# A change to a kernel

A Trainium2 kernel in Tile for eight cores. Each change is traced through the code before it is run; then its result is given, and at the end why.

## The inputs

From the reference program:

~~~python
kernel_name = 'mk_decoder_preln_d1_seqx_r4_b667c4'
~~~

The reference program's inputs, by name, type and shape, before any split over the cores:

~~~text
x: bfloat16 [4, 512, 256]
ctx_1024: bfloat16 [4, 1601, 256]
L0_attn_Wz_f: bfloat16 [256, 256]
L0_attn_bz_f: bfloat16 [256]
L0_attn_Wh_f: bfloat16 [256, 256]
L0_attn_bh_f: bfloat16 [256]
L0_attn_Wz_b: bfloat16 [256, 256]
L0_attn_bz_b: bfloat16 [256]
L0_attn_Wh_b: bfloat16 [256, 256]
L0_attn_bh_b: bfloat16 [256]
L0_attn_W_out: bfloat16 [512, 256]
L0_attn_b_out: bfloat16 [256]
L0_xattn_Wq: bfloat16 [256, 256]
L0_xattn_Wk: bfloat16 [256, 256]
L0_xattn_Wv: bfloat16 [256, 256]
L0_ffn_Wq: bfloat16 [256, 512]
L0_ffn_bq: bfloat16 [512]
L0_ffn_bn_gamma: bfloat16 [64]
L0_ffn_bn_beta: bfloat16 [64]
L0_ffn_sub_key0: bfloat16 [32, 32]
L0_ffn_sub_key1: bfloat16 [32, 32]
L0_ffn_expert_down: bfloat16 [256, 256]
L0_ffn_expert_up: bfloat16 [256, 256]
~~~

## The kernel

This version passes the check below.

~~~python
import contextlib
import ml_dtypes
import numpy as np
import concourse.bass as bass
import concourse.tile as tile
from concourse import mybir
from concourse.kernels.custom_comms.operand import DstId, remote_transfer
from concourse.libnrt import (
    TRN2_NUM_CORES_PER_NODE,
    PhysicalAddress,
    get_dma_mask_from_physical,
    logical_to_physical_core_id,
)
F32 = mybir.dt.float32
BF = mybir.dt.bfloat16
AF = mybir.ActivationFunctionType
ALU = mybir.AluOpType
AX = mybir.AxisListType
NT = 1601
NB = 13
REM = NT - 12 * 128
LN2 = float(np.log(2.0))
GROUP = [list(range(8))]
def input_shard_spec():
    return {
        "x": (("core_a", "core_b"), None, None),
        "ctx_1024": (("core_a", "core_b"), None, None),
        "L0_attn_Wz_f": (None, "hbm"),
        "L0_attn_Wh_f": (None, "hbm"),
        "L0_attn_Wz_b": (None, "hbm"),
        "L0_attn_Wh_b": (None, "hbm"),
        "L0_attn_bz_f": ("hbm",),
        "L0_attn_bh_f": ("hbm",),
        "L0_attn_bz_b": ("hbm",),
        "L0_attn_bh_b": ("hbm",),
    }
def _consts():
    eye = np.eye(128, dtype=np.float32)
    bones = np.zeros((128, 4), np.float32)
    for g in range(4):
        bones[g * 32 : (g + 1) * 32, g] = 1.0
    cb = np.concatenate([eye, bones], axis=1)
    p = np.arange(128)
    fold = (p[:, None] % 64 == p[None, :] % 64).astype(np.float32) / 16.0
    return cb.astype(ml_dtypes.bfloat16), fold
def _arms(tc, engine=mybir.EngineType.Pool):
    for arm in tc.SwitchCoreId([engine], n=4 * TRN2_NUM_CORES_PER_NODE):
        base = arm.logical - arm.logical % 8
        here = base % TRN2_NUM_CORES_PER_NODE
        def peer(r, here=here, arm=arm):
            phys = logical_to_physical_core_id(here + r, arm.node_id_4, trn_type="TRN2")
            pa = PhysicalAddress.from_phys(phys)
            return DstId(rid=pa.rid, pnc=pa.pnc), get_dma_mask_from_physical(arm.pa.phys, phys)
        yield arm.logical % 8, peer
def kernel(tc, ins, outs):
    nc = tc.nc
    out = outs[0]
    pid = nc.partition_id()
    half = pid % 2
    cb_np, fold_np = _consts()
    cb_d = nc.inline_tensor(cb_np, name="cb_tab")
    fold_d = nc.inline_tensor(fold_np, name="fold_tab")
    V, S, P, T = nc.vector, nc.scalar, nc.gpsimd, nc.tensor
    with (
        tc.tile_pool(name="sb", bufs=1) as sb,
        tc.tile_pool(name="wk", bufs=2) as wk,
        tc.tile_pool(name="ps", bufs=4, space=bass.MemoryType.PSUM) as ps,
        tc.tile_pool(name="acc", bufs=4, space=bass.MemoryType.PSUM) as acc,
        contextlib.ExitStack() as stack,
    ):
        def pst(shape, dt=F32):
            return ps.tile(shape, dt, name="b", tag="b")
        def act(t):
            return acc.tile(t, F32, name="a", tag="a")
        hR = sb.tile([128, 2, 256], BF, name="hR")
        alls = sb.tile([128, 8, 2], F32, name="alls")
        every = sb.tile([128, 8, 2, 256], BF, name="every")
        cc = stack.enter_context(
            tc.collective(replica_groups=GROUP, shared_outs=[hR[:], alls[:], every[:]], sems=5)
        )
        stack.enter_context(tc.manual_schedule())
        def kp(ap):
            return ap.rearrange("(k p) e -> p k e", p=128)
        def row(ap):
            return ap.rearrange("(o d) -> o d", o=1)
        load = nc.sync.dma_start
        x = sb.tile([128, 4, 256], BF, name="x")
        for i in range(2):
            load(
                out=x[:, 2 * i : 2 * i + 2],
                in_=ins["x"][0, i * 256 : i * 256 + 256, :].rearrange("(n p) d -> p n d", p=128),
            )
        cbt = sb.tile([128, 132], BF, name="cbt")
        load(out=cbt[:], in_=cb_d[:])
        ident = cbt[:, 0:128]
        bones = cbt[:, 128:132]
        ctx = sb.tile([128, NB, 256], BF, name="ctx")
        c0 = ins["ctx_1024"][0]
        def load_ctx(i):
            load(
                out=ctx[:, 6 * i : 6 * i + 6, :],
                in_=c0[768 * i : 768 * i + 768, :].rearrange("(p n) d -> p n d", n=6),
            )
        load_ctx(0)
        Wz = sb.tile([128, 2, 2, 128], BF, name="Wz")
        Wh = sb.tile([128, 2, 2, 128], BF, name="Wh")
        for d, sfx in ((0, "f"), (1, "b")):
            for W, nm in ((Wz, "Wz"), (Wh, "Wh")):
                load(out=W[:, d], in_=kp(ins[f"L0_attn_{nm}_{sfx}"][:, :]))
        load_ctx(1)
        Wx = sb.tile([128, 3, 2, 256], BF, name="Wx")
        for i, nm in ((0, "Wq"), (1, "Wk")):
            load(out=Wx[:, i], in_=kp(ins[f"L0_xattn_{nm}"][:, :]))
        load(out=ctx[0:REM, 12, :], in_=c0[1536:NT, :])
        load(out=Wx[:, 2], in_=kp(ins["L0_xattn_Wv"][:, :]))
        Wo = sb.tile([128, 2, 2, 256], BF, name="Wo")
        wo4 = ins["L0_attn_W_out"][:, :].rearrange("(d h p) e -> h p d e", d=2, h=2)
        for k in range(2):
            src = half if k == 0 else 1 - half
            load(out=Wo[:, :, k, :], in_=wo4[bass.ds(src, 1)].rearrange("o p d e -> p (o d) e"))
        xo = sb.tile([128, 2, 256], BF, name="xo")
        load(out=xo[:], in_=ins["x"][0, bass.ds(half * 256, 256), :].rearrange("(n p) d -> p n d", p=128))
        keys = sb.tile([128, 32], BF, name="keys")
        for g in range(4):
            load(out=keys[g * 32 : g * 32 + 32, :], in_=ins[f"L0_ffn_sub_key{g % 2}"][:, :])
        Wf = sb.tile([128, 2, 512], BF, name="Wf")
        load(out=Wf[:], in_=kp(ins["L0_ffn_Wq"][:, :]))
        dn = sb.tile([128, 2, 256], BF, name="dn")
        load(out=dn[:], in_=kp(ins["L0_ffn_expert_down"][:, :]))
        up = sb.tile([128, 2, 256], BF, name="up")
        load(out=up[:], in_=kp(ins["L0_ffn_expert_up"][:, :]))
        fold = sb.tile([128, 128], F32, name="fold")
        load(out=fold[:], in_=fold_d[:])
        rows = sb.tile([4, 128], BF, name="rows")
        for i, nm in enumerate(("bz_f", "bz_b", "bh_f", "bh_b")):
            P.dma_start(out=rows[i : i + 1, :], in_=row(ins[f"L0_attn_{nm}"]))
        bo = sb.tile([1, 256], BF, name="bo")
        P.dma_start(out=bo[:], in_=row(ins["L0_attn_b_out"]))
        bq = sb.tile([1, 512], BF, name="bq")
        P.dma_start(out=bq[:], in_=row(ins["L0_ffn_bq"]))
        rows2 = sb.tile([2, 128], BF, name="rows2")
        wrm = sb.tile([128, 512], BF, name="wrm")
        V.memset(wrm[:], 0.0)
        ones = sb.tile([1, 256], BF, name="ones")
        V.memset(ones[:], 1.0)
        cst = sb.tile([128, 4], F32, name="cst")
        V.memset(cst[:, 0:1], 1e-5)
        V.memset(cst[:, 1:2], 0.0)
        V.memset(cst[:, 2:3], 10.0 * LN2)
        eps, zero, ln_half = cst[:, 0:1], cst[:, 1:2], cst[:, 2:3]
        kd = sb.tile([128, 128], BF, name="kd")
        Vp = sb.tile([128, NB, 257], BF, name="Vp")
        V.memset(kd[:], 0.0)
        V.memset(Vp[:, :, 256:257], 1.0)
        def rstd_of(dst, var):
            S.activation(dst, var, AF.Ln, bias=eps)
            S.activation(dst, dst, AF.Exp, bias=zero, scale=-0.5)
        def rnorm_of(dst, ss):
            S.activation(dst, ss, AF.Ln, bias=zero, scale=float(2**20))
            S.activation(dst, dst, AF.Exp, bias=ln_half, scale=-0.5)
        def mm(o, lhsT, rhs, start, stop):
            T.matmul(o, lhsT=lhsT, rhs=rhs, start=start, stop=stop)
        def warm(n):
            w = pst([128, 512])
            for _ in range(n):
                mm(w[:], wrm[:, 0:128], wrm[:], True, True)
        LNEXP = "natural_log_exp_and_others"
        S.preload_act_table_set(LNEXP)
        warm(9)
        st = sb.tile([128, 4, 6], F32, name="st1")
        mv = sb.tile([128, 4, 2], F32, name="mv1")
        rs = sb.tile([128, 4], F32, name="rs1")
        xn = sb.tile([128, 4, 256], BF, name="xn")
        xnT = sb.tile([128, 2, 512], BF, name="xnT")
        for i in range(2):
            for j in (2 * i, 2 * i + 1):
                V.bn_stats(st[:, j], x[:, j])
            for j in (2 * i, 2 * i + 1):
                V.bn_aggr(mv[:, j], st[:, j])
            rstd_of(rs[:, 2 * i : 2 * i + 2], mv[:, 2 * i : 2 * i + 2, 1])
        def norm1(j, eng):
            eng.tensor_scalar(xn[:, j], x[:, j], mv[:, j, 0:1], rs[:, j : j + 1], ALU.subtract, ALU.mult)
        xps = [pst([128, 2, 256], BF) for _ in range(2)]
        def tr1(j):
            for dh in range(2):
                T.transpose(
                    xps[j // 2][:, dh, (j % 2) * 128 : (j % 2) * 128 + 128], xn[:, j, dh * 128 : dh * 128 + 128], ident
                )
        norm1(0, V)
        norm1(1, V)
        norm1(3, P)
        norm1(2, V)
        for j in (0, 1, 2, 3):
            tr1(j)
        for i in range(2):
            V.tensor_copy(xnT[:, :, i * 256 : i * 256 + 256], xps[i][:])
        S.preload_act_table_set("sigmoid_and_others")
        pb = pst([128, 4])
        mm(pb[:], rows[:], ident[0:4, 0:4], True, True)
        bias = sb.tile([128, 4], F32, name="bias")
        bh5 = sb.tile([128, 2], F32, name="bh5")
        V.tensor_copy(bias[:], pb[:])
        V.tensor_scalar(bh5[:], pb[:, 2:4], 0.5, None, ALU.add)
        hT = sb.tile([128, 2, 512], BF, name="hT")
        pks, phs = [], []
        def proj(dr):
            pk, ph = act([128, 512]), act([128, 512])
            for W, p in ((Wz, pk), (Wh, ph)):
                for kt in range(2):
                    mm(p[:], W[:, dr, kt], xnT[:, kt], kt == 0, kt == 1)
            pks.append(pk)
            phs.append(ph)
        ctxT = sb.tile([128, 2, NB * 128], BF, name="ctxT")
        KpT = sb.tile([128, 2, NB * 128], BF, name="KpT")
        def pre_t(j0, jn, dh):
            pt = pst([128, 1024], BF)
            w = 0
            for j in range(jn):
                pr = REM if j0 + j == 12 else 128
                T.transpose(
                    pt[:, j * 128 : j * 128 + pr],
                    ctx[0:pr, j0 + j, dh * 128 : dh * 128 + 128],
                    ident[0:pr, 0:pr],
                )
                w += pr
            return ctxT[:, dh, j0 * 128 : j0 * 128 + w], pt[:, 0:w]
        proj(0)
        proj(1)
        cA = [pre_t(0, 6, dh) for dh in range(2)]
        for o, i in cA:
            V.tensor_copy(o, i)
        zs, sgs, as_, bs = [], [], [], []
        for dr in range(2):
            zs.append(wk.tile([128, 512], BF, name="z"))
            sgs.append(wk.tile([128, 512], BF, name="sg"))
            as_.append(wk.tile([128, 512], F32, name="a"))
            bs.append(wk.tile([128, 512], BF, name="b"))
        u = sb.tile([128, 512], BF, name="u")
        for dr in range(2):
            S.activation(zs[dr][:], pks[dr][:], AF.Sigmoid, bias=bias[:, dr : dr + 1])
            S.activation(sgs[dr][:], phs[dr][:], AF.Sigmoid, bias=bias[:, 2 + dr : 3 + dr])
            P.tensor_scalar(as_[dr][:], zs[dr][:], -1.0, 1.0, ALU.mult, ALU.add)
        S.activation(u[:], phs[1][:], AF.Identity, bias=bh5[:, 1:2])
        def send_h(dr):
            for r, peer in _arms(tc):
                dst, mask = peer(r ^ 1)
                o = (1 - r % 2) * 256
                cc.remote_dma_fused(
                    [
                        remote_transfer(
                            dst_ids=[dst], dma_engine_mask=mask, remote_sem=cc.sems[dr].sem,
                            src=hT[:, dr, o : o + 256], dst=hR[:, dr],
                        )
                    ]
                )
                cc.wait_inc(cc.sems[dr], bin(mask).count("1"), acquire=[hR[:, dr]])
        V.scalar_tensor_tensor(sgs[0][:], phs[0][:], bh5[:, 0:1], sgs[0][:], ALU.add, ALU.max)
        V.tensor_tensor(bs[0][:], zs[0][:], sgs[0][:], ALU.mult)
        V.tensor_tensor_scan(hT[:, 0], as_[0][:], bs[0][:], 0.0, ALU.mult, ALU.add)
        send_h(0)
        V.tensor_tensor(sgs[1][:], u[:], sgs[1][:], ALU.max)
        V.tensor_tensor(bs[1][:], zs[1][:], sgs[1][:], ALU.mult)
        V.tensor_tensor_scan(hT[:, 1], as_[1][:, ::-1], bs[1][:, ::-1], 0.0, ALU.mult, ALU.add)
        send_h(1)
        MT = sb.tile([128, 2, 256], BF, name="MT")
        pm = pst([128, 512])
        for dk in range(2):
            for e in range(2):
                mm(
                    pm[:, dk * 256 : dk * 256 + 256],
                    Wx[:, 1, e, dk * 128 : dk * 128 + 128], Wx[:, 0, e, :], e == 0, e == 1,
                )
        S.copy(MT[:].rearrange("p a b -> p (a b)"), pm[:])
        S.preload_act_table_set(LNEXP)
        for dh in range(2):
            o, i = pre_t(6, 7, dh)
            S.copy(o, i)
        WvT = sb.tile([128, 2, 256], BF, name="WvT")
        pv = pst([128, 2, 256], BF)
        for e in range(2):
            for d in range(2):
                T.transpose(pv[:, d, e * 128 : e * 128 + 128], Wx[:, 2, e, d * 128 : d * 128 + 128], ident)
        V.tensor_copy(WvT[:], pv[:])
        def pre_k(c, w, dq, eng):
            pk = pst([128, 512])
            for dk in range(2):
                mm(pk[:, 0:w], MT[:, dk, dq * 128 : dq * 128 + 128], ctxT[:, dk, c : c + w], dk == 0, dk == 1)
            eng(KpT[:, dq, c : c + w], pk[:, 0:w])
        def pre_v(j0, jn, eng):
            pv = pst([128, 2, 256])
            pr = REM if j0 == 12 else 128
            for j in range(jn):
                t = (j0 + j) * 128
                for d in range(2):
                    mm(pv[0:pr, j], ctxT[:, d, t : t + pr], WvT[:, d], d == 0, d == 1)
            eng(Vp[0:pr, j0 : j0 + jn, 0:256], pv[0:pr, 0:jn])
        pre_k(0, 512, 0, S.copy)
        pre_k(0, 512, 1, V.tensor_copy)
        pre_k(512, 512, 0, S.copy)
        pre_k(512, 512, 1, V.tensor_copy)
        pre_k(1024, 512, 0, S.copy)
        pre_k(1024, 512, 1, S.copy)
        px = act([128, 2, 256])
        for tb in range(2):
            o = px[:, tb]
            mm(o, ident, xo[:, tb], True, False)
            mm(o, ones[:, 0:128], bo[:], False, False)
            for dr in range(2):
                mm(o, hT[:, dr, bass.ds(half * 256 + tb * 128, 128)], Wo[:, dr, 0], False, False)
            for dr in range(2):
                mm(o, hR[:, dr, tb * 128 : tb * 128 + 128], Wo[:, dr, 1], False, dr == 1)
        for dq in range(2):
            pre_k(1536, REM, dq, S.copy)
        def ln_tiles(nm):
            return (
                sb.tile([128, 2, 6], F32, name="st" + nm),
                sb.tile([128, 2, 2], F32, name="mv" + nm),
                sb.tile([128, 2], F32, name="rs" + nm),
                sb.tile([128, 2, 256], BF, name="y" + nm),
                sb.tile([128, 2, 256], BF, name="T" + nm),
            )
        def ln_stats(L, src, tb):
            s, m, r, y, t = L
            V.bn_stats(s[:, tb], src[:, tb])
            V.bn_aggr(m[:, tb], s[:, tb])
            rstd_of(r[:, tb : tb + 1], m[:, tb, 1:2])
        def ln_apply(L, src, tb):
            s, m, r, y, t = L
            V.tensor_scalar(y[:, tb], src[:, tb], m[:, tb, 0:1], r[:, tb : tb + 1], ALU.subtract, ALU.mult)
            p = pst([128, 2, 128], BF)
            for d in range(2):
                T.transpose(p[:, d], y[:, tb, d * 128 : d * 128 + 128], ident)
            return p
        def ln_evict(L, p, tb):
            V.tensor_copy(L[4][:, :, tb * 128 : tb * 128 + 128], p[:])
        L2 = ln_tiles("2")
        ln_stats(L2, px, 0)
        ln_stats(L2, px, 1)
        pre_v(12, 1, S.copy)
        pre_v(0, 2, S.copy)
        p0 = ln_apply(L2, px, 0)
        p1 = ln_apply(L2, px, 1)
        ln_evict(L2, p0, 0)
        ln_evict(L2, p1, 1)
        qT = L2[4]
        PT = sb.tile([128, NB, 256], BF, name="PT")
        po = [act([128, 257]) for _ in range(2)]
        bl = [[12]] + [[j, j + 1] for j in range(0, 12, 2)]
        def dots(blk):
            pr = REM if blk[0] == 12 else 128
            pd = pst([128, 2, 256])
            for i, t in enumerate(blk):
                for d in range(2):
                    mm(pd[0:pr, i], KpT[:, d, t * 128 : t * 128 + pr], qT[:, d], d == 0, d == 1)
            S.activation(
                PT[0:pr, blk[0] : blk[0] + len(blk)], pd[0:pr, 0 : len(blk)], AF.Exp, bias=zero[0:pr], scale=1.0 / 16
            )
        def av(blk, s):
            pr = REM if blk[0] == 12 else 128
            for t in blk:
                mm(po[s][:], PT[0:pr, t, s * 128 : s * 128 + 128], Vp[0:pr, t], t == 12, t == 11)
        ksq = sb.tile([128, 32], F32, name="ksq")
        kss = sb.tile([128, 1], F32, name="kss")
        x2 = sb.tile([128, 2, 256], F32, name="x2")
        dots(bl[0])
        dots(bl[1])
        pre_v(2, 2, V.tensor_copy)
        dots(bl[2])
        pre_v(4, 2, V.tensor_copy)
        av(bl[0], 0)
        dots(bl[3])
        pre_v(6, 2, V.tensor_copy)
        av(bl[1], 0)
        V.tensor_copy(x2[:], px[:])
        dots(bl[4])
        pre_v(8, 2, V.tensor_copy)
        av(bl[2], 0)
        dots(bl[5])
        pre_v(10, 2, V.tensor_copy)
        av(bl[3], 0)
        dots(bl[6])
        for b in bl[4:]:
            av(b, 0)
        V.tensor_tensor(ksq[:], keys[:], keys[:], ALU.mult)
        V.reduce_sum(kss[:], ksq[:], axis=AX.X)
        V.tensor_scalar(kss[:], kss[:], 1e-24, None, ALU.max)
        rnorm_of(kss[:], kss[:])
        for g in range(4):
            s = slice(g * 32, g * 32 + 32)
            V.tensor_scalar(kd[s, s], keys[s, :], kss[s, :], None, ALU.mult)
        x3 = sb.tile([128, 2, 256], F32, name="x3")
        rz = sb.tile([128, 2], F32, name="rz")
        L3 = ln_tiles("3")
        hT3 = L3[4]
        def resid(s):
            V.reciprocal(rz[:, s : s + 1], po[s][:, 256:257])
            V.scalar_tensor_tensor(
                x3[:, s], po[s][:, 0:256], rz[:, s : s + 1], x2[:, s], ALU.mult, ALU.add
            )
            ln_stats(L3, x3, s)
        pqs, pes = [], []
        def queries(s):
            pq = act([128, 4, 128])
            ts = slice(s * 128, s * 128 + 128)
            for hp in range(4):
                mm(pq[:, hp], bq[:, hp * 128 : hp * 128 + 128], ones[:, 0:128], True, False)
                for d in range(2):
                    mm(pq[:, hp], Wf[:, d, hp * 128 : hp * 128 + 128], hT3[:, d, ts], False, d == 1)
            pqs.append(pq)
        def experts(s):
            pe = pst([128, 2, 128])
            ts = slice(s * 128, s * 128 + 128)
            for e in range(2):
                for d in range(2):
                    mm(pe[:, e], dnT[:, d, e * 128 : e * 128 + 128], hT3[:, d, ts], d == 0, d == 1)
            pes.append(pe)
        sq = sb.tile([128, 2, 6], F32, name="stq")
        e2 = sb.tile([128, 2], F32, name="e2")
        resid(0)
        av(bl[0], 1)
        av(bl[1], 1)
        av(bl[2], 1)
        KB = sb.tile([128, 128], BF, name="KB")
        dnT = sb.tile([128, 2, 256], BF, name="dnT")
        pkd = pst([128, 128], BF)
        T.transpose(pkd[:], kd[:], ident)
        pd = pst([128, 2, 256], BF)
        for e in range(2):
            for d in range(2):
                T.transpose(pd[:, d, e * 128 : e * 128 + 128], dn[:, e, d * 128 : d * 128 + 128], ident)
        for b in bl[3:]:
            av(b, 1)
        p0 = ln_apply(L3, x3, 0)
        ln_evict(L3, p0, 0)
        V.tensor_copy(KB[:], pkd[:])
        V.tensor_copy(dnT[:], pd[:])
        queries(0)
        resid(1)
        experts(0)
        V.bn_stats(sq[:, 0], pqs[0][:].rearrange("p a b -> p (a b)"))
        p1 = ln_apply(L3, x3, 1)
        ln_evict(L3, p1, 1)
        queries(1)
        V.bn_stats(sq[:, 1], pqs[1][:].rearrange("p a b -> p (a b)"))
        V.bn_aggr(e2[:], sq[:])
        V.scalar_tensor_tensor(e2[:, 1:2], e2[:, 0:1], e2[:, 0:1], e2[:, 1:2], ALU.mult, ALU.add)
        experts(1)
        for i, nm in enumerate(("bn_gamma", "bn_beta")):
            P.dma_start(
                out=rows2[i : i + 1, :].rearrange("o (k d) -> o k d", k=2),
                in_=row(ins[f"L0_ffn_{nm}"]).unsqueeze(1).broadcast_to([1, 2, 64]),
            )
        cc.remote_dma_broadcast_einops(alls[:], e2[:], remote_sem=cc.sems[2], repeat="R p f -> S p R f")
        cc.wait_inc(cc.sems[2], 16, acquire=[alls[:]])
        pg = pst([128, 2])
        mm(pg[:], rows2[:], ident[0:2, 0:2], True, True)
        gb = sb.tile([128, 3], F32, name="gb")
        V.tensor_copy(gb[:, 0:2], pg[:])
        V.tensor_scalar(gb[:, 2:3], pg[:, 0:1], -1.0, None, ALU.mult)
        G = sb.tile([128, 2, 256], BF, name="G")
        S.preload_act_table_set("gelu_and_others")
        for s in range(2):
            S.activation(G[:, :, s * 128 : s * 128 + 128], pes[s][:], AF.Gelu, bias=zero)
        S.preload_act_table_set(LNEXP)
        pf = pst([128, 8, 2])
        mm(pf[:].rearrange("p a b -> p (a b)"), fold[:], alls[:].rearrange("p a b -> p (a b)"), True, True)
        mb = sb.tile([128, 3], F32, name="mb")
        V.reduce_sum(mb[:, 0:2], pf[:].rearrange("p r f -> p f r"), axis=AX.X)
        V.scalar_tensor_tensor(mb[:, 2:3], mb[:, 0:1], mb[:, 0:1], mb[:, 1:2], ALU.mult, ALU.subtract)
        ab = sb.tile([128, 3], F32, name="ab")
        rb = sb.tile([128, 1], F32, name="rb")
        S.activation(rb[:], mb[:, 2:3], AF.Ln, bias=eps, scale=-1.0)
        S.activation(rb[:], rb[:], AF.Exp, bias=zero, scale=-0.5)
        V.tensor_tensor(ab[:, 2:3], rb[:], gb[:, 2:3], ALU.mult)
        V.tensor_tensor(ab[:, 0:1], rb[:], gb[:, 0:1], ALU.mult)
        V.scalar_tensor_tensor(ab[:, 1:2], mb[:, 0:1], ab[:, 2:3], gb[:, 1:2], ALU.mult, ALU.add)
        qh = sb.tile([128, 2, 4, 128], BF, name="qh")
        qs = sb.tile([128, 2, 4, 128], BF, name="qs")
        fl = "p a b -> p (a b)"
        V.tensor_scalar(
            qh[:, 0].rearrange(fl), pqs[0][:].rearrange(fl), ab[:, 0:1], ab[:, 1:2], ALU.mult, ALU.add
        )
        S.activation(qs[:, 0], pqs[0][:], AF.Square, bias=ab[:, 1:2], scale=ab[:, 0:1])
        S.activation(qh[:, 1], pqs[1][:], AF.Identity, bias=ab[:, 1:2], scale=ab[:, 0:1])
        scs, nns, s1s, rns, m8s = [], [], [], [], []
        def scores(tb):
            sc = act([128, 8, 2, 32])
            nn = pst([128, 16])
            for hp in range(4):
                mm(sc[:, 2 * hp : 2 * hp + 2].rearrange("p a b c -> p (a b c)"), qh[:, tb, hp], KB[:], True, True)
            for hp in range(4):
                mm(nn[:, hp * 4 : hp * 4 + 4], qs[:, tb, hp], bones, True, True)
            scs.append(sc)
            nns.append(nn)
            s1s.append(wk.tile([128, 8, 32], F32, name="s1"))
            rns.append(wk.tile([128, 8, 2], F32, name="rn"))
            m8s.append(wk.tile([128, 8, 2, 8], F32, name="m8"))
        def norms(tb):
            rnf = rns[tb][:].rearrange("p a b -> p (a b)")
            V.tensor_scalar(rnf, nns[tb][:], 1e-24, None, ALU.max)
            rnorm_of(rnf, rnf)
        def tops(tb, s):
            for h in range(8):
                V.max(m8s[tb][:, h, s], scs[tb][:, h, s])
        def bc(ap, n):
            return ap.unsqueeze(2).broadcast_to([128, 8, n])
        u1s, k1s, t4s, P1s = [], [], [], []
        for tb in range(2):
            u1s.append(wk.tile([128, 8, 32], F32, name="u1"))
            k1s.append(wk.tile([128, 8, 32], F32, name="k1"))
            t4s.append(wk.tile([128, 8, 3, 8], F32, name="t4"))
            P1s.append(wk.tile([128, 32, 8], BF, name="P1"))
        def side1(tb):
            u1, k1, rn, m8 = u1s[tb], k1s[tb], rns[tb], m8s[tb]
            P.tensor_tensor(u1[:], s1s[tb][:], bc(m8[:, :, 1, 0], 32), ALU.subtract)
            P.tensor_tensor(u1[:], u1[:], bc(rn[:, :, 1], 32), ALU.mult)
            V.tensor_tensor(k1[:], scs[tb][:, :, 1], bc(m8[:, :, 1, 3], 32), ALU.is_ge)
            S.activation(u1[:], u1[:], AF.Exp, bias=zero)
            P.tensor_tensor(P1s[tb][:].rearrange("p j h -> p h j"), k1[:], u1[:], ALU.mult)
        def side0(tb):
            sc, rn, m8, t4 = scs[tb], rns[tb], m8s[tb], t4s[tb]
            V.tensor_tensor(t4[:, :, 0:2], m8[:], m8[:, :, :, 0:1].broadcast_to([128, 8, 2, 8]), ALU.subtract)
            V.tensor_tensor(t4[:, :, 2], sc[:, :, 0, 0:8], bc(m8[:, :, 0, 0], 8), ALU.subtract)
            V.tensor_tensor(t4[:, :, 0:2], t4[:, :, 0:2], rn[:].unsqueeze(3).broadcast_to([128, 8, 2, 8]), ALU.mult)
            V.tensor_tensor(t4[:, :, 2], t4[:, :, 2], bc(rn[:, :, 0], 8), ALU.mult)
            S.activation(t4[:], t4[:], AF.Exp, bias=zero)
        pws = []
        def weights(tb):
            sc, m8, t4 = scs[tb], m8s[tb], t4s[tb]
            k0 = wk.tile([128, 8, 8], F32, name="k0")
            P0 = wk.tile([128, 8, 8], BF, name="P0")
            Z = wk.tile([128, 8, 2], F32, name="Z")
            R = wk.tile([128, 1], F32, name="R")
            V.tensor_tensor(k0[:], sc[:, :, 0, 0:8], bc(m8[:, :, 0, 3], 8), ALU.is_ge)
            V.reduce_sum(Z[:], t4[:, :, 0:2, 0:4], axis=AX.X)
            V.reciprocal(Z[:], Z[:])
            V.tensor_tensor(k0[:], k0[:], t4[:, :, 2], ALU.mult)
            V.tensor_tensor(k0[:], k0[:], bc(Z[:, :, 0], 8), ALU.mult)
            V.tensor_tensor(P0[:].rearrange("p i h -> p h i"), k0[:], bc(Z[:, :, 1], 8), ALU.mult)
            V.reduce_sum(R[:], k0[:].rearrange("p a b -> p (a b)"), axis=AX.X)
            V.tensor_scalar(R[:], R[:], -1.0, 8.0, ALU.mult, ALU.add)
            prod = wk.tile([128, 8, 32, 8], BF, name="prod")
            pw = pst([128, 2, 128])
            for e in range(2):
                es = slice(e * 4, e * 4 + 4)
                V.tensor_tensor(
                    prod[:, es],
                    P0[:, es].unsqueeze(2).broadcast_to([128, 4, 32, 8]),
                    P1s[tb][:].unsqueeze(1).broadcast_to([128, 4, 32, 8]),
                    ALU.mult,
                )
                if e == 1:
                    V.tensor_tensor(prod[:, 7, 31, 0:1], prod[:, 7, 31, 0:1], R[:], ALU.add)
                for h in range(8):
                    mm(pw[:, e], prod[:, es, :, h].rearrange("p a b -> p (a b)"), ident, h == 0, h == 7)
            pws.append(pw)
        yo = sb.tile([128, 2, 256], BF, name="yo")
        GW = sb.tile([128, 2, 256], BF, name="GW")
        def finish(tb):
            tbs = slice(tb * 128, tb * 128 + 128)
            py = pst([128, 256])
            for e in range(2):
                V.tensor_tensor(GW[:, e, tbs], G[:, e, tbs], pws[tb][:, e], ALU.mult)
                mm(py[:], GW[:, e, tbs], up[:, e], e == 0, e == 1)
            V.tensor_tensor(yo[:, tb], py[:], x3[:, tb], ALU.add)
            for r, peer in _arms(tc):
                if r != 0:
                    dst, mask = peer(0)
                    cc.remote_dma_fused(
                        [
                            remote_transfer(
                                dst_ids=[dst], dma_engine_mask=mask, remote_sem=cc.sems[3 + tb].sem,
                                src=yo[:, tb], dst=every[:, r, tb],
                            )
                        ]
                    )
                else:
                    n = sum(bin(peer(q)[1]).count("1") for q in range(1, 8))
                    cc.wait_inc(cc.sems[3 + tb], n, acquire=[every[:, :, tb]])
            def rows_of(k, b0, b1):
                o = k * 256 + tb * 128
                return out[b0:b1, o : o + 128, :].rearrange("b p d -> p b d")
            for r, _ in _arms(tc, mybir.EngineType.SP):
                if r == 0:
                    nc.sync.dma_start(out=rows_of(0, 0, 1), in_=yo[:, tb : tb + 1, :])
                    nc.sync.dma_start(out=rows_of(0, 1, 4), in_=every[:, 2::2, tb, :])
                    nc.sync.dma_start(out=rows_of(1, 0, 4), in_=every[:, 1::2, tb, :])
        scores(0)
        norms(0)
        S.copy(s1s[0][:], scs[0][:, :, 1, :])
        S.activation(qs[:, 1], pqs[1][:], AF.Square, bias=ab[:, 1:2], scale=ab[:, 0:1])
        scores(1)
        S.copy(s1s[1][:], scs[1][:, :, 1, :])
        tops(0, 1)
        tops(0, 0)
        side1(0)
        side0(0)
        norms(1)
        tops(1, 1)
        weights(0)
        tops(1, 0)
        side1(1)
        side0(1)
        finish(0)
        weights(1)
        finish(1)
~~~

## The check

Each version is built for the chip and then run in the instruction-level simulator with its race detector on. The run must end, and the outputs must be finite and agree with the reference within bounds. A version can fail by a data race, a semaphore race, a deadlock, NaN or inf, wrong values, a read of memory that it has not written, or a refusal by the build. The simulator fills memory that was never written with NaN and refuses most reads of bytes that still belong to an earlier tile. Tile gives a tile its slot at its first write; tiles of one tag take their slots in the order in which the code first writes them, while other ready work may be reordered; a deadlock over slots is found when the kernel is built.

## Change 1, to the kernel above

~~~diff
--- before.py
+++ after.py
@@ -65,7 +65,8 @@
         tc.tile_pool(name="sb", bufs=1) as sb,
         tc.tile_pool(name="wk", bufs=2) as wk,
         tc.tile_pool(name="ps", bufs=4, space=bass.MemoryType.PSUM) as ps,
-        tc.tile_pool(name="acc", bufs=4, space=bass.MemoryType.PSUM) as acc,
+        tc.tile_pool(name="acc", bufs=3, space=bass.MemoryType.PSUM) as acc,
+        tc.tile_pool(name="wps", bufs=1, space=bass.MemoryType.PSUM) as wps,
         contextlib.ExitStack() as stack,
     ):
         def pst(shape, dt=F32):
@@ -75,8 +76,13 @@
         hR = sb.tile([128, 2, 256], BF, name="hR")
         alls = sb.tile([128, 8, 2], F32, name="alls")
         every = sb.tile([128, 8, 2, 256], BF, name="every")
+        Kp = sb.tile([128, 12, 2, 128], BF, name="Kp")
+        Kr = sb.tile([128, 2, 66], BF, name="Kr")
+        Vp = sb.tile([128, NB, 257], BF, name="Vp")
         cc = stack.enter_context(
-            tc.collective(replica_groups=GROUP, shared_outs=[hR[:], alls[:], every[:]], sems=5)
+            tc.collective(
+                replica_groups=GROUP, shared_outs=[hR[:], alls[:], every[:], Kp[:], Kr[:], Vp[:]], sems=7
+            )
         )
         stack.enter_context(tc.manual_schedule())
         def kp(ap):
@@ -94,25 +100,22 @@
         load(out=cbt[:], in_=cb_d[:])
         ident = cbt[:, 0:128]
         bones = cbt[:, 128:132]
-        ctx = sb.tile([128, NB, 256], BF, name="ctx")
+        ctx = sb.tile([128, 7, 256], BF, name="ctx")
         c0 = ins["ctx_1024"][0]
-        def load_ctx(i):
-            load(
-                out=ctx[:, 6 * i : 6 * i + 6, :],
-                in_=c0[768 * i : 768 * i + 768, :].rearrange("(p n) d -> p n d", n=6),
-            )
-        load_ctx(0)
+        load(
+            out=ctx[:, 0:6, :],
+            in_=c0[bass.ds(half * 800, 768), :].rearrange("(p n) d -> p n d", n=6),
+        )
         Wz = sb.tile([128, 2, 2, 128], BF, name="Wz")
         Wh = sb.tile([128, 2, 2, 128], BF, name="Wh")
         for d, sfx in ((0, "f"), (1, "b")):
             for W, nm in ((Wz, "Wz"), (Wh, "Wh")):
                 load(out=W[:, d], in_=kp(ins[f"L0_attn_{nm}_{sfx}"][:, :]))
-        load_ctx(1)
         Wx = sb.tile([128, 3, 2, 256], BF, name="Wx")
-        for i, nm in ((0, "Wq"), (1, "Wk")):
+        for i, nm in ((0, "Wq"), (1, "Wk"), (2, "Wv")):
             load(out=Wx[:, i], in_=kp(ins[f"L0_xattn_{nm}"][:, :]))
-        load(out=ctx[0:REM, 12, :], in_=c0[1536:NT, :])
-        load(out=Wx[:, 2], in_=kp(ins["L0_xattn_Wv"][:, :]))
+        load(out=ctx[0:32, 6, :], in_=c0[bass.ds(half * 800 + 768, 32), :])
+        load(out=ctx[32:33, 6, :], in_=c0[1600:NT, :])
         Wo = sb.tile([128, 2, 2, 256], BF, name="Wo")
         wo4 = ins["L0_attn_W_out"][:, :].rearrange("(d h p) e -> h p d e", d=2, h=2)
         for k in range(2):
@@ -149,9 +152,10 @@
         V.memset(cst[:, 2:3], 10.0 * LN2)
         eps, zero, ln_half = cst[:, 0:1], cst[:, 1:2], cst[:, 2:3]
         kd = sb.tile([128, 128], BF, name="kd")
-        Vp = sb.tile([128, NB, 257], BF, name="Vp")
         V.memset(kd[:], 0.0)
-        V.memset(Vp[:, :, 256:257], 1.0)
+        V.memset(Vp[:, 0:6, 256:257], 1.0)
+        V.memset(Vp[32:64, 12, 256:257], 1.0)
+        V.memset(Vp[64:65, 12, 256:257], 1.0)
         def rstd_of(dst, var):
             S.activation(dst, var, AF.Ln, bias=eps)
             S.activation(dst, dst, AF.Exp, bias=zero, scale=-0.5)
@@ -160,13 +164,13 @@
             S.activation(dst, dst, AF.Exp, bias=ln_half, scale=-0.5)
         def mm(o, lhsT, rhs, start, stop):
             T.matmul(o, lhsT=lhsT, rhs=rhs, start=start, stop=stop)
-        def warm(n):
-            w = pst([128, 512])
+        wt = wps.tile([128, 512], F32, name="wt")
+        def warm(n, w=512):
             for _ in range(n):
-                mm(w[:], wrm[:, 0:128], wrm[:], True, True)
+                mm(wt[:, 0:w], wrm[:, 0:128], wrm[:, 0:w], True, True)
         LNEXP = "natural_log_exp_and_others"
         S.preload_act_table_set(LNEXP)
-        warm(9)
+        warm(10)
         st = sb.tile([128, 4, 6], F32, name="st1")
         mv = sb.tile([128, 4, 2], F32, name="mv1")
         rs = sb.tile([128, 4], F32, name="rs1")
@@ -186,49 +190,45 @@
                 T.transpose(
                     xps[j // 2][:, dh, (j % 2) * 128 : (j % 2) * 128 + 128], xn[:, j, dh * 128 : dh * 128 + 128], ident
                 )
+        ctxT = sb.tile([128, 2, 801], BF, name="ctxT")
+        def pre_t(dh):
+            pt = pst([128, 1024], BF)
+            for j in range(6):
+                T.transpose(pt[:, j * 128 : j * 128 + 128], ctx[:, j, dh * 128 : dh * 128 + 128], ident)
+            return pt
         norm1(0, V)
         norm1(1, V)
-        norm1(3, P)
+        tr1(0)
+        tr1(1)
+        V.tensor_copy(xnT[:, :, 0:256], xps[0][:])
         norm1(2, V)
-        for j in (0, 1, 2, 3):
-            tr1(j)
-        for i in range(2):
-            V.tensor_copy(xnT[:, :, i * 256 : i * 256 + 256], xps[i][:])
+        norm1(3, V)
+        cA0 = pre_t(0)
+        tr1(2)
+        tr1(3)
+        V.tensor_copy(xnT[:, :, 256:512], xps[1][:])
+        cA1 = pre_t(1)
+        V.tensor_copy(ctxT[:, 0, 0:768], cA0[:, 0:768])
         S.preload_act_table_set("sigmoid_and_others")
-        pb = pst([128, 4])
-        mm(pb[:], rows[:], ident[0:4, 0:4], True, True)
-        bias = sb.tile([128, 4], F32, name="bias")
-        bh5 = sb.tile([128, 2], F32, name="bh5")
-        V.tensor_copy(bias[:], pb[:])
-        V.tensor_scalar(bh5[:], pb[:, 2:4], 0.5, None, ALU.add)
         hT = sb.tile([128, 2, 512], BF, name="hT")
         pks, phs = [], []
         def proj(dr):
-            pk, ph = act([128, 512]), act([128, 512])
+            pk = act([128, 512])
+            ph = act([128, 512]) if dr == 0 else pst([128, 512])
             for W, p in ((Wz, pk), (Wh, ph)):
                 for kt in range(2):
                     mm(p[:], W[:, dr, kt], xnT[:, kt], kt == 0, kt == 1)
             pks.append(pk)
             phs.append(ph)
-        ctxT = sb.tile([128, 2, NB * 128], BF, name="ctxT")
-        KpT = sb.tile([128, 2, NB * 128], BF, name="KpT")
-        def pre_t(j0, jn, dh):
-            pt = pst([128, 1024], BF)
-            w = 0
-            for j in range(jn):
-                pr = REM if j0 + j == 12 else 128
-                T.transpose(
-                    pt[:, j * 128 : j * 128 + pr],
-                    ctx[0:pr, j0 + j, dh * 128 : dh * 128 + 128],
-                    ident[0:pr, 0:pr],
-                )
-                w += pr
-            return ctxT[:, dh, j0 * 128 : j0 * 128 + w], pt[:, 0:w]
         proj(0)
+        pb = wt[:, 0:4]
+        mm(pb, rows[:], ident[0:4, 0:4], True, True)
+        bias = sb.tile([128, 4], F32, name="bias")
+        bh5 = sb.tile([128, 2], F32, name="bh5")
+        V.tensor_copy(bias[:], pb)
+        V.tensor_scalar(bh5[:], pb[:, 2:4], 0.5, None, ALU.add)
         proj(1)
-        cA = [pre_t(0, 6, dh) for dh in range(2)]
-        for o, i in cA:
-            V.tensor_copy(o, i)
+        V.tensor_copy(ctxT[:, 1, 0:768], cA1[:, 0:768])
         zs, sgs, as_, bs = [], [], [], []
         for dr in range(2):
             zs.append(wk.tile([128, 512], BF, name="z"))
@@ -271,35 +271,66 @@
                     Wx[:, 1, e, dk * 128 : dk * 128 + 128], Wx[:, 0, e, :], e == 0, e == 1,
                 )
         S.copy(MT[:].rearrange("p a b -> p (a b)"), pm[:])
-        S.preload_act_table_set(LNEXP)
+        pr = pst([128, 2, 64], BF)
         for dh in range(2):
-            o, i = pre_t(6, 7, dh)
-            S.copy(o, i)
+            T.transpose(pr[:, dh, 0:33], ctx[0:33, 6, dh * 128 : dh * 128 + 128], ident[0:33, 0:33])
+        S.copy(ctxT[:, :, 768:801], pr[:, :, 0:33])
         WvT = sb.tile([128, 2, 256], BF, name="WvT")
         pv = pst([128, 2, 256], BF)
         for e in range(2):
             for d in range(2):
                 T.transpose(pv[:, d, e * 128 : e * 128 + 128], Wx[:, 2, e, d * 128 : d * 128 + 128], ident)
-        V.tensor_copy(WvT[:], pv[:])
+        S.copy(WvT[:], pv[:])
         def pre_k(c, w, dq, eng):
             pk = pst([128, 512])
             for dk in range(2):
                 mm(pk[:, 0:w], MT[:, dk, dq * 128 : dq * 128 + 128], ctxT[:, dk, c : c + w], dk == 0, dk == 1)
-            eng(KpT[:, dq, c : c + w], pk[:, 0:w])
+            if c < 768:
+                j, n = c // 128, w // 128
+                eng(Kp[:, j : j + n, dq, :], pk[:, 0:w].rearrange("p (n t) -> p n t", n=n))
+            else:
+                eng(Kr[:, dq, 32:65], pk[:, 0:w])
         def pre_v(j0, jn, eng):
             pv = pst([128, 2, 256])
-            pr = REM if j0 == 12 else 128
+            pr = 33 if j0 == 6 else 128
             for j in range(jn):
                 t = (j0 + j) * 128
                 for d in range(2):
                     mm(pv[0:pr, j], ctxT[:, d, t : t + pr], WvT[:, d], d == 0, d == 1)
-            eng(Vp[0:pr, j0 : j0 + jn, 0:256], pv[0:pr, 0:jn])
-        pre_k(0, 512, 0, S.copy)
-        pre_k(0, 512, 1, V.tensor_copy)
-        pre_k(512, 512, 0, S.copy)
-        pre_k(512, 512, 1, V.tensor_copy)
-        pre_k(1024, 512, 0, S.copy)
-        pre_k(1024, 512, 1, S.copy)
+            if j0 < 6:
+                eng(Vp[:, j0 : j0 + jn, 0:256], pv[:, 0:jn])
+            else:
+                eng(Vp[32:64, 12, 0:256], pv[0:32, 0])
+                eng(Vp[64:65, 12, 0:256], pv[32:33, 0])
+        for dq in range(2):
+            pre_k(0, 512, dq, S.copy)
+        for dq in range(2):
+            pre_k(512, 256, dq, S.copy)
+        for dq in range(2):
+            pre_k(768, 33, dq, S.copy)
+        S.preload_act_table_set(LNEXP)
+        pre_v(6, 1, V.tensor_copy)
+        pre_v(0, 2, V.tensor_copy)
+        pre_v(2, 2, S.copy)
+        pre_v(4, 2, S.copy)
+        def send_ctx(k):
+            for r, peer in _arms(tc):
+                dst, mask = peer(r ^ 1)
+                if k == 0:
+                    pairs = ((Kp[:, 0:6], Kp[:, 6:12]), (Kr[:, 0, 32:64], Kr[:, 0, 0:32]), (Kr[:, 1, 32:64], Kr[:, 1, 0:32]))
+                else:
+                    pairs = ((Vp[:, 0:6], Vp[:, 6:12]), (Vp[32:64, 12], Vp[0:32, 12]))
+                for a, b in pairs:
+                    cc.remote_dma_fused(
+                        [
+                            remote_transfer(
+                                dst_ids=[dst], dma_engine_mask=mask, remote_sem=cc.sems[5 + k].sem, src=a, dst=b
+                            )
+                        ]
+                    )
+                cc.wait_inc(cc.sems[5 + k], len(pairs) * bin(mask).count("1"), acquire=[b for _, b in pairs])
+        send_ctx(0)
+        send_ctx(1)
         px = act([128, 2, 256])
         for tb in range(2):
             o = px[:, tb]
@@ -309,8 +340,6 @@
                 mm(o, hT[:, dr, bass.ds(half * 256 + tb * 128, 128)], Wo[:, dr, 0], False, False)
             for dr in range(2):
                 mm(o, hR[:, dr, tb * 128 : tb * 128 + 128], Wo[:, dr, 1], False, dr == 1)
-        for dq in range(2):
-            pre_k(1536, REM, dq, S.copy)
         def ln_tiles(nm):
             return (
                 sb.tile([128, 2, 6], F32, name="st" + nm),
@@ -336,8 +365,6 @@
         L2 = ln_tiles("2")
         ln_stats(L2, px, 0)
         ln_stats(L2, px, 1)
-        pre_v(12, 1, S.copy)
-        pre_v(0, 2, S.copy)
         p0 = ln_apply(L2, px, 0)
         p1 = ln_apply(L2, px, 1)
         ln_evict(L2, p0, 0)
@@ -345,49 +372,40 @@
         qT = L2[4]
         PT = sb.tile([128, NB, 256], BF, name="PT")
         po = [act([128, 257]) for _ in range(2)]
-        bl = [[12]] + [[j, j + 1] for j in range(0, 12, 2)]
+        bl = [[j, j + 1] for j in range(0, 12, 2)] + [[12]]
         def dots(blk):
             pr = REM if blk[0] == 12 else 128
             pd = pst([128, 2, 256])
             for i, t in enumerate(blk):
                 for d in range(2):
-                    mm(pd[0:pr, i], KpT[:, d, t * 128 : t * 128 + pr], qT[:, d], d == 0, d == 1)
+                    mm(pd[0:pr, i], Kp[:, t, d] if t < 12 else Kr[:, d, 0:pr], qT[:, d], d == 0, d == 1)
             S.activation(
                 PT[0:pr, blk[0] : blk[0] + len(blk)], pd[0:pr, 0 : len(blk)], AF.Exp, bias=zero[0:pr], scale=1.0 / 16
             )
         def av(blk, s):
             pr = REM if blk[0] == 12 else 128
             for t in blk:
-                mm(po[s][:], PT[0:pr, t, s * 128 : s * 128 + 128], Vp[0:pr, t], t == 12, t == 11)
+                mm(po[s][:], PT[0:pr, t, s * 128 : s * 128 + 128], Vp[0:pr, t], t == 0, t == 12)
         ksq = sb.tile([128, 32], F32, name="ksq")
         kss = sb.tile([128, 1], F32, name="kss")
         x2 = sb.tile([128, 2, 256], F32, name="x2")
-        dots(bl[0])
-        dots(bl[1])
-        pre_v(2, 2, V.tensor_copy)
-        dots(bl[2])
-        pre_v(4, 2, V.tensor_copy)
-        av(bl[0], 0)
-        dots(bl[3])
-        pre_v(6, 2, V.tensor_copy)
-        av(bl[1], 0)
-        V.tensor_copy(x2[:], px[:])
-        dots(bl[4])
-        pre_v(8, 2, V.tensor_copy)
-        av(bl[2], 0)
-        dots(bl[5])
-        pre_v(10, 2, V.tensor_copy)
-        av(bl[3], 0)
-        dots(bl[6])
-        for b in bl[4:]:
-            av(b, 0)
         V.tensor_tensor(ksq[:], keys[:], keys[:], ALU.mult)
         V.reduce_sum(kss[:], ksq[:], axis=AX.X)
         V.tensor_scalar(kss[:], kss[:], 1e-24, None, ALU.max)
+        V.tensor_copy(x2[:], px[:])
+        dots(bl[0])
+        dots(bl[1])
         rnorm_of(kss[:], kss[:])
         for g in range(4):
             s = slice(g * 32, g * 32 + 32)
             V.tensor_scalar(kd[s, s], keys[s, :], kss[s, :], None, ALU.mult)
+        KB = sb.tile([128, 128], BF, name="KB")
+        dnT = sb.tile([128, 2, 256], BF, name="dnT")
+        for i in range(2, 7):
+            dots(bl[i])
+            av(bl[i - 2], 0)
+        av(bl[5], 0)
+        av(bl[6], 0)
         x3 = sb.tile([128, 2, 256], F32, name="x3")
         rz = sb.tile([128, 2], F32, name="rz")
         L3 = ln_tiles("3")
@@ -417,29 +435,24 @@
         sq = sb.tile([128, 2, 6], F32, name="stq")
         e2 = sb.tile([128, 2], F32, name="e2")
         resid(0)
-        av(bl[0], 1)
-        av(bl[1], 1)
-        av(bl[2], 1)
-        KB = sb.tile([128, 128], BF, name="KB")
-        dnT = sb.tile([128, 2, 256], BF, name="dnT")
+        for b in bl:
+            av(b, 1)
         pkd = pst([128, 128], BF)
         T.transpose(pkd[:], kd[:], ident)
         pd = pst([128, 2, 256], BF)
         for e in range(2):
             for d in range(2):
                 T.transpose(pd[:, d, e * 128 : e * 128 + 128], dn[:, e, d * 128 : d * 128 + 128], ident)
-        for b in bl[3:]:
-            av(b, 1)
         p0 = ln_apply(L3, x3, 0)
-        ln_evict(L3, p0, 0)
+        S.copy(hT3[:, :, 0:128], p0[:])
+        queries(0)
+        resid(1)
         V.tensor_copy(KB[:], pkd[:])
         V.tensor_copy(dnT[:], pd[:])
-        queries(0)
-        resid(1)
+        p1 = ln_apply(L3, x3, 1)
+        S.copy(hT3[:, :, 128:256], p1[:])
+        V.bn_stats(sq[:, 0], pqs[0][:].rearrange("p a b -> p (a b)"))
         experts(0)
-        V.bn_stats(sq[:, 0], pqs[0][:].rearrange("p a b -> p (a b)"))
-        p1 = ln_apply(L3, x3, 1)
-        ln_evict(L3, p1, 1)
         queries(1)
         V.bn_stats(sq[:, 1], pqs[1][:].rearrange("p a b -> p (a b)"))
         V.bn_aggr(e2[:], sq[:])
@@ -480,28 +493,33 @@
         V.tensor_scalar(
             qh[:, 0].rearrange(fl), pqs[0][:].rearrange(fl), ab[:, 0:1], ab[:, 1:2], ALU.mult, ALU.add
         )
-        S.activation(qs[:, 0], pqs[0][:], AF.Square, bias=ab[:, 1:2], scale=ab[:, 0:1])
         S.activation(qh[:, 1], pqs[1][:], AF.Identity, bias=ab[:, 1:2], scale=ab[:, 0:1])
-        scs, nns, s1s, rns, m8s = [], [], [], [], []
+        S.activation(qs[:, 0], qh[:, 0], AF.Square, bias=zero)
+        sc0s, sc1s, nns, s1s, rns, m8s = [], [], [], [], [], []
         def scores(tb):
-            sc = act([128, 8, 2, 32])
-            nn = pst([128, 16])
-            for hp in range(4):
-                mm(sc[:, 2 * hp : 2 * hp + 2].rearrange("p a b c -> p (a b c)"), qh[:, tb, hp], KB[:], True, True)
+            sc1 = pst([128, 4, 2, 32])
+            sc0 = pst([128, 4, 2, 32])
+            nn = act([128, 16])
+            kb = KB[:].rearrange("p (h s k) -> p h s k", h=2, s=2)
+            for s, sc in ((1, sc1), (0, sc0)):
+                for hp in range(4):
+                    mm(sc[:, hp], qh[:, tb, hp], kb[:, :, s], True, True)
             for hp in range(4):
                 mm(nn[:, hp * 4 : hp * 4 + 4], qs[:, tb, hp], bones, True, True)
-            scs.append(sc)
+            sc0s.append(sc0[:].rearrange("p a b k -> p (a b) k"))
+            sc1s.append(sc1[:].rearrange("p a b k -> p (a b) k"))
             nns.append(nn)
             s1s.append(wk.tile([128, 8, 32], F32, name="s1"))
             rns.append(wk.tile([128, 8, 2], F32, name="rn"))
             m8s.append(wk.tile([128, 8, 2, 8], F32, name="m8"))
+            S.copy(s1s[tb][:], sc1s[tb])
         def norms(tb):
             rnf = rns[tb][:].rearrange("p a b -> p (a b)")
             V.tensor_scalar(rnf, nns[tb][:], 1e-24, None, ALU.max)
             rnorm_of(rnf, rnf)
-        def tops(tb, s):
-            for h in range(8):
-                V.max(m8s[tb][:, h, s], scs[tb][:, h, s])
+        def tops(tb, s, hs=range(8)):
+            for h in hs:
+                V.max(m8s[tb][:, h, s], (sc0s, s1s)[s][tb][:, h])
         def bc(ap, n):
             return ap.unsqueeze(2).broadcast_to([128, 8, n])
         u1s, k1s, t4s, P1s = [], [], [], []
@@ -514,24 +532,24 @@
             u1, k1, rn, m8 = u1s[tb], k1s[tb], rns[tb], m8s[tb]
             P.tensor_tensor(u1[:], s1s[tb][:], bc(m8[:, :, 1, 0], 32), ALU.subtract)
             P.tensor_tensor(u1[:], u1[:], bc(rn[:, :, 1], 32), ALU.mult)
-            V.tensor_tensor(k1[:], scs[tb][:, :, 1], bc(m8[:, :, 1, 3], 32), ALU.is_ge)
+            V.tensor_tensor(k1[:], s1s[tb][:], bc(m8[:, :, 1, 3], 32), ALU.is_ge)
             S.activation(u1[:], u1[:], AF.Exp, bias=zero)
             P.tensor_tensor(P1s[tb][:].rearrange("p j h -> p h j"), k1[:], u1[:], ALU.mult)
         def side0(tb):
-            sc, rn, m8, t4 = scs[tb], rns[tb], m8s[tb], t4s[tb]
+            sc, rn, m8, t4 = sc0s[tb], rns[tb], m8s[tb], t4s[tb]
             V.tensor_tensor(t4[:, :, 0:2], m8[:], m8[:, :, :, 0:1].broadcast_to([128, 8, 2, 8]), ALU.subtract)
-            V.tensor_tensor(t4[:, :, 2], sc[:, :, 0, 0:8], bc(m8[:, :, 0, 0], 8), ALU.subtract)
+            V.tensor_tensor(t4[:, :, 2], sc[:, :, 0:8], bc(m8[:, :, 0, 0], 8), ALU.subtract)
             V.tensor_tensor(t4[:, :, 0:2], t4[:, :, 0:2], rn[:].unsqueeze(3).broadcast_to([128, 8, 2, 8]), ALU.mult)
             V.tensor_tensor(t4[:, :, 2], t4[:, :, 2], bc(rn[:, :, 0], 8), ALU.mult)
             S.activation(t4[:], t4[:], AF.Exp, bias=zero)
         pws = []
         def weights(tb):
-            sc, m8, t4 = scs[tb], m8s[tb], t4s[tb]
+            sc, m8, t4 = sc0s[tb], m8s[tb], t4s[tb]
             k0 = wk.tile([128, 8, 8], F32, name="k0")
             P0 = wk.tile([128, 8, 8], BF, name="P0")
             Z = wk.tile([128, 8, 2], F32, name="Z")
             R = wk.tile([128, 1], F32, name="R")
-            V.tensor_tensor(k0[:], sc[:, :, 0, 0:8], bc(m8[:, :, 0, 3], 8), ALU.is_ge)
+            V.tensor_tensor(k0[:], sc[:, :, 0:8], bc(m8[:, :, 0, 3], 8), ALU.is_ge)
             V.reduce_sum(Z[:], t4[:, :, 0:2, 0:4], axis=AX.X)
             V.reciprocal(Z[:], Z[:])
             V.tensor_tensor(k0[:], k0[:], t4[:, :, 2], ALU.mult)
@@ -540,7 +558,7 @@
             V.reduce_sum(R[:], k0[:].rearrange("p a b -> p (a b)"), axis=AX.X)
             V.tensor_scalar(R[:], R[:], -1.0, 8.0, ALU.mult, ALU.add)
             prod = wk.tile([128, 8, 32, 8], BF, name="prod")
-            pw = pst([128, 2, 128])
+            pw = act([128, 2, 128])
             for e in range(2):
                 es = slice(e * 4, e * 4 + 4)
                 V.tensor_tensor(
@@ -558,7 +576,7 @@
         GW = sb.tile([128, 2, 256], BF, name="GW")
         def finish(tb):
             tbs = slice(tb * 128, tb * 128 + 128)
-            py = pst([128, 256])
+            py = act([128, 256])
             for e in range(2):
                 V.tensor_tensor(GW[:, e, tbs], G[:, e, tbs], pws[tb][:, e], ALU.mult)
                 mm(py[:], GW[:, e, tbs], up[:, e], e == 0, e == 1)
@@ -586,19 +604,17 @@
                     nc.sync.dma_start(out=rows_of(0, 1, 4), in_=every[:, 2::2, tb, :])
                     nc.sync.dma_start(out=rows_of(1, 0, 4), in_=every[:, 1::2, tb, :])
         scores(0)
+        tops(0, 0)
         norms(0)
-        S.copy(s1s[0][:], scs[0][:, :, 1, :])
-        S.activation(qs[:, 1], pqs[1][:], AF.Square, bias=ab[:, 1:2], scale=ab[:, 0:1])
+        S.activation(qs[:, 1], qh[:, 1], AF.Square, bias=zero)
         scores(1)
-        S.copy(s1s[1][:], scs[1][:, :, 1, :])
         tops(0, 1)
-        tops(0, 0)
         side1(0)
         side0(0)
         norms(1)
+        tops(1, 0)
         tops(1, 1)
         weights(0)
-        tops(1, 0)
         side1(1)
         side0(1)
         finish(0)
~~~

### Trace

1. Diff inventory.
   - Pools: `acc` 4→3, new `wps` with 1 buffer.
   - New shared tiles `Kp`, `Kr`, `Vp`; `sems=7`.
   - `ctx` becomes 7 tiles, loaded from `half * 800`.
   - `Vp` memsets split by partition.
   - `warm` uses `wt`; `pb` is `wt[:, 0:4]`.
   - Prologue reordered; `proj(1)` takes `ph` from `ps`.
   - `pre_k` and `pre_v` cover half the context; new `send_ctx` on `sems[5]` and `sems[6]`.
   - `bl` puts block 12 last; `av` flags change.
   - KB/dnT evictions reordered; hT3 evicted by `S.copy`.
   - Scores split into `sc1`, `sc0` in `ps`; `nn`, `pw`, `py` in `acc`.
   - `qs` is squared from `qh`.

2. Bank total: 4 + 3 + 1 = 8 banks of 2 KiB, which is all of PSUM. `wt` is 512 fp32, one bank; `ctxT`'s `pt` is 1024 bf16, one bank. The largest new SBUF tile, `Kp`, is 6144 bytes per partition, and `KpT` (6656) and most of `ctxT` go away. Space closes.

3. Do the `ps` slots cycle without a stall? First writes: `xps[0]` s0, `cA0` s1, `xps[1]` s2, `cA1` s3, `ph1` s0, `pm` s2, `pr` s1, `pv` s3, first `pre_k` s0. `ph1` needs the `xnT[:, :, 0:256]` copy, which is early on VectorE. `pre_k` needs `ph1` freed by `sgs[1]` and `u`, both on ScalarE before `MT`'s copy. No release depends on a later tile.

4. Tail of `ps`: `pkd`, `pd`, `p0`, `p1`, then `pe0` and `pe1`, each in one of their slots; the matmuls of both need the `dnT` copy, which VectorE issues behind `V.tensor_copy(KB[:], pkd[:])`. Could the KB copy, now after `resid(1)`, wait on TensorE work behind it? `resid(1)` needs `av(b, 1)`, issued before `pkd`; `queries(0)` needs hT3 from ScalarE. No cycle. `pg` and `pf` take the remaining two of the slots of `pkd`, `pd`, `p0` and `p1`; the four score tiles then take those of `pe0`, `pe1` (after Gelu), `pg` and `pf`. Nothing later in `ps` is requested.

5. `acc` with three slots: `pk0` a0, `ph0` a1, `pk1` a2, `px` a0, `po0` a1, `po1` a2, `pq0` a0 (after the `x2` copy, now earlier), `pq1` a1 (after `resid(0)`), `nn0` a2 (after `resid(1)`), `nn1` a0 (after `qh[:, 0]`), `pw0` a1 (after `qh[:, 1]`), `py0` a2 (after `norms(0)`), `pw1` a0 (after `norms(1)`), `py1` a1 (after `GW` of token block 0). Does `nn1` hold `pq0` open through `qs`? No: `S.activation(qs[:, 0], qh[:, 0], ...)` reads SBUF. Every release is issued earlier.

6. Context coverage. Half 0 loads rows 0–767 and 768–799; half 1 loads 800–1567 and 1568–1599; both load row 1600 into `ctx[32:33, 6]`. Own 800 + peer 800 + 1 = 1601. Keys and values share one ordering: `Kp` tiles 0–5 own, 6–11 peer; the last block has 0–31 peer, 32–63 own, 64 row 1600, that is `REM` = 65. Softmax sums do not depend on key order.

7. The remainder transpose writes `pr[:, dh, 0:33]`, 33 bf16 elements. The Trainium skill's PSUM page says an odd count zeroes the half-word after the last element; that is column 33, and the copy reads `0:33`. The second row begins at byte 128. Harmless.

8. Is every byte of `Vp[0:65, 12]` written? `pre_v(6, 1, ...)` writes `Vp[32:64, 12, 0:256]` from `pv[0:32, 0]` and `Vp[64:65, ...]` from `pv[32:33, 0]`. Memsets set column 256 at 32–63 and 64. The peer's `Vp[32:64, 12]`, 257 columns, lands in `Vp[0:32, 12]`, ones included. `Vp[:, 6:12]` likewise comes with its ones. Starts 0, 32, 64 are quadrant starts; the Trainium skill's VectorE page judges input and output quadrants separately, treating a difference as a timing matter. The shifted copies have a single tensor input.

9. `Kr`: local columns 32–64, remote 0–31 for each `dq`; `dots` reads `0:65`. Column 65 is never read. `Kp[:, j : j + n, dq, :]` with w=512 covers j=0..3, with w=256 covers j=4,5.

10. Semaphore counts. `send_ctx(0)` sends three transfers on `sems[5]` and waits for `len(pairs)` = 3 times the mask count; `send_ctx(1)` sends two on `sems[6]` and waits for 2 times it. Totals equal full arrival, so no subset meets the wait. Sems 0–2, 3–4, 5–6 are distinct. `acquire` names every destination, so `dots` and `av` follow the wait. Each core sends before waiting, so the pair cannot block itself; `send_h` precedes on the same queue on both cores.

11. Could a remote write meet a local write in `Kp`, `Kr` or `Vp`? Destinations 6–11, columns 0–31 and partitions 0–31 are disjoint from local writes, and no source is rewritten. All three are in `shared_outs`, as `hR` is. The transfer of 32 partitions between different partition ranges goes through a helper whose body is not printed; it stays an open point, not a fault.

12. `av` accumulation: for s=0 blocks 0..4 in the loop, then 5, 6; for s=1 `for b in bl`. t=0 carries start, t=12 carries stop and is last. The short t=12 matmul has K=65 but writes all 128 output partitions, so it adds.

13. Scores: KB columns are (h, s, k) = (2, 2, 32); `kb[:, :, s]` gives [128, 2, 32] into `sc[:, hp]`. Flattened heads are 2·hp+h, as before. Each is a single matmul with start, so clearing bits in the bank loses no data. `tops(·, 1)` reads `s1`, an exact fp32 copy made in `scores`. `sc0` gives `[:, :, 0:8]` consistently.

14. `pb` in `wt`: warm matmuls precede it in TensorE order, and `pb` is overwritten with start before VectorE reads it. Squaring bf16 `qh` changes norms only by rounding. Square is used under LNEXP in both versions.

15. Weighing: nothing followed ends in a failure. The riskiest access is the peer's write into partly local `Vp` and `Kr`; disjoint ranges and `acquire=[b for _, b in pairs]` close it. The residue is the unseen transfer helper with 32 partitions. The forecast is a pass.

Verdict before the run: it passes the check (chance of passing: 78 in 100).

### Result

The version passed the check.

## Why change 1 passed

A near version failed with a data race:

~~~text
concourse.bass_interp.WorkerRaceCondition: Worker process crashed during simulation: 2 (exit code 1), 3 (exit code 1), 7 (exit code 1)
Worker 2 raised bass_rust.RaceCondition: Multi-core race on Kr_120: prior op issued by core 1, current op issued by core 0 (detected on core 1)
WRITE(Kr_120) without proper synchronization with prior op WRITE(Kr_120) which is core 1 Activation instruction #17, but this WRITE is only synchronized with core 1 Activation instructions through #0.
The two writes touch different bytes of one aligned 4-byte SBUF block, which the hardware read-modify-writes as a unit.
[cut]
~~~

From that version to this one (the hunks that bear on the fault; 2 others are left out):

~~~diff
--- before.py
+++ after.py
@@ -78,5 +78,5 @@
         every = sb.tile([128, 8, 2, 256], BF, name="every")
         Kp = sb.tile([128, 12, 2, 128], BF, name="Kp")
-        Kr = sb.tile([128, 2, REM], BF, name="Kr")
+        Kr = sb.tile([128, 2, 66], BF, name="Kr")
         Vp = sb.tile([128, NB, 257], BF, name="Vp")
         cc = stack.enter_context(
@@ -288,5 +290,5 @@
                 eng(Kp[:, j : j + n, dq, :], pk[:, 0:w].rearrange("p (n t) -> p n t", n=n))
             else:
-                eng(Kr[:, dq, 0:33], pk[:, 0:w])
+                eng(Kr[:, dq, 32:65], pk[:, 0:w])
         def pre_v(j0, jn, eng):
             pv = pst([128, 2, 256])
@@ -313,7 +318,7 @@
                 dst, mask = peer(r ^ 1)
                 if k == 0:
-                    pairs = ((Kp[:, 0:6], Kp[:, 6:12]), (Kr[:, 0, 0:32], Kr[:, 0, 33:65]), (Kr[:, 1, 0:32], Kr[:, 1, 33:65]))
+                    pairs = ((Kp[:, 0:6], Kp[:, 6:12]), (Kr[:, 0, 32:64], Kr[:, 0, 0:32]), (Kr[:, 1, 32:64], Kr[:, 1, 0:32]))
                 else:
-                    pairs = ((Vp[:, 0:6], Vp[:, 6:12]), (Vp[0:32, 12], Vp[33:65, 12]))
+                    pairs = ((Vp[:, 0:6], Vp[:, 6:12]), (Vp[32:64, 12], Vp[0:32, 12]))
                 for a, b in pairs:
                     cc.remote_dma_fused(
@@ -374,5 +379,5 @@
             for i, t in enumerate(blk):
                 for d in range(2):
-                    mm(pd[0:pr, i], Kp[:, t, d] if t < 12 else Kr[:, d], qT[:, d], d == 0, d == 1)
+                    mm(pd[0:pr, i], Kp[:, t, d] if t < 12 else Kr[:, d, 0:pr], qT[:, d], d == 0, d == 1)
             S.activation(
                 PT[0:pr, blk[0] : blk[0] + len(blk)], pd[0:pr, 0 : len(blk)], AF.Exp, bias=zero[0:pr], scale=1.0 / 16
~~~

The place most easily broken is the 33-column remainder of the keys, where one core's ScalarE write and the peer's remote write share a row of `Kr`. In the passing version `eng(Kr[:, dq, 32:65], pk[:, 0:w])` writes bytes 64 to 129 of a row, and the peer writes `Kr[:, 0, 0:32]`, bytes 0 to 63. With 66 columns a row is 132 bytes, so row `dq` = 1 starts at byte 132, a multiple of 4. No aligned 4-byte block of `Kr` then holds both local and remote bytes.

The near version wrote `Kr[:, dq, 0:33]` locally and received into `Kr[:, 0, 33:65]`. Bytes 64–65 were local and 66–67 remote: one aligned block. The message names this kind of conflict, without the byte numbers: "The two writes touch different bytes of one aligned 4-byte SBUF block", with core 1's Activation instruction #17 as the prior write and core 0 as issuer. Which `dq` #17 belongs to is not printed. With `REM` = 65 columns, row 1 began at byte 130, so its columns 32 and 33 lay in separate blocks, but byte 130 shared a block with row 0's remote column 64.

The deciding rule, that a local engine's write and a peer's remote write to disjoint bytes within one aligned 4-byte SBUF block still conflict, comes from the message. `acquire=` orders later accesses of the receiver, not its own earlier write against the peer's send.

In `Vp`, block 12 is divided on partition boundaries, while tiles 0–5, 6–11 and 12 meet within a row at bytes 3084 and 6168, both multiples of 4.

The trace in hindsight. The forecast was right. Step 11 decided it, but only by disjoint ranges: "Destinations 6–11, columns 0–31 and partitions 0–31 are disjoint from local writes". True, yet the near version's `0:33` and `33:65` were disjoint too and raced; the 4-byte block was never tested. Step 9 dismissed the deciding width with "Column 65 is never read": true, but that column pads a row from 130 to 132 bytes.

Step 10's "so `dots` and `av` follow the wait" holds through `acquire`, not because `wait_inc` blocks.

The pass settles, in the simulator, step 11's open helper with its different partition ranges; no chip run is shown. Step 15's "disjoint ranges and `acquire=[b for _, b in pairs]` close it" does not hold: disjoint ranges can still share a 4-byte block, and `acquire` orders only the receiver's later accesses.

To carry over. Where a local engine and a peer's remote write share an SBUF row, check in bytes that every boundary between them, including the start of each following row, falls on a multiple of 4; disjoint columns alone are not enough.
